# A change to a kernel

A Trainium2 kernel in raw Bass. Each change is traced through the code before it is run; then its result is given, and at the end why.

## The inputs

From the reference program:

~~~python
kernel_name = 'mk_lm_tower_d1_tok_ids2048_r4_fe0bb3'
~~~

The reference program's inputs, by name, type and shape:

~~~text
x: int32 [2, 1024]
L0_tok_hot_token_ids: int32 [8000]
L0_tok_hot_emb_w: float32 [8000, 512]
L0_tok_cold_emb_w: float32 [24000, 128]
L0_tok_proj_w: float32 [512, 128]
L0_attn_w_project: float32 [1536, 512]
L0_attn_w_out: float32 [512, 512]
L0_ffn_Wr: float32 [16, 512]
L0_ffn_bias: float32 [16]
L0_ffn_Wg: float32 [16, 512, 256]
L0_ffn_Wu: float32 [16, 512, 256]
L0_ffn_Wd: float32 [16, 256, 512]
L0_ffn_sWg: float32 [512, 256]
L0_ffn_sWu: float32 [512, 256]
L0_ffn_sWd: float32 [256, 512]
~~~

## The kernel

This version passes the check below. Parts that the changes do not touch are left out, as marked.

~~~python
from contextlib import ExitStack
import concourse.bass as bass
from concourse import mybir
F32 = mybir.dt.float32
F32R = mybir.dt.float32r
BF16 = mybir.dt.bfloat16
I32 = mybir.dt.int32
U32 = mybir.dt.uint32
ALU = mybir.AluOpType
ACT = mybir.ActivationFunctionType
AX = mybir.AxisListType
P = 128
VOCAB, NUM_HOT, NUM_COLD = 32000, 8000, 24000
BATCH, SEQ, D = 2, 1024, 512
T = BATCH * SEQ
NT = T // P
KC = D // P
LATENT = 128
HEADS, HD = 16, 32
GROUPS, GH = HEADS // 4, 4
ATT_SCALE = float(HD) ** -0.5
QT = SEQ // P
LN_EPS = 1e-5
E, TOPK, FF = 16, 2, 256
W_EPS = 1e-9
HI = VOCAB // 256
HOT_P, HOT_C = 125, 64
# ... lines 28 to 38 stand in the diff
class Chain:
    def __init__(self, eng, sem, start=0):
        self.eng, self.sem, self.n = eng, sem, start
    def __call__(self, ins):
        ins.then_inc(self.sem, 1)
        self.n = self.n + 1
        self.eng.wait_ge(self.sem, self.n)
def build(nc, a, out):
    ctx = ExitStack()
    with ctx:
        def sb(name, shape, dt=F32, where=ctx):
            return where.enter_context(nc.sbuf_tensor(name, shape, dt))
        def sem(name):
            return ctx.enter_context(nc.semaphore(name))
        ident = sb("ident", [P, P])
        ident_bf = sb("ident_bf", [P, P], BF16)
        tri_bf = sb("tri_bf", [P, P], BF16)
        ones_bf = sb("ones_bf", [P, P], BF16)
        mask_row = sb("mask_row", [P, QT * P], BF16)
        iota_bf = sb("iota_bf", [P, 256], BF16)
        half_neg = sb("half_neg", [P, 1])
        iota_e = sb("iota_e", [P, E])
        iota_p128 = sb("iota_p128", [P, T // P])
        iota_j = sb("iota_j", [P, TILES])
        iota_f = sb("iota_f", [P, P])
        tok_no1 = sb("tok_no1", [P, NT])
        upto_e = sb("upto_e", [P, E, E])
        psum = ctx.enter_context(nc.psum_tensor("psum", [P, 8, 512], F32))
        def bank(i, n=1):
            return psum[:, i:i + n, :].rearrange("p a n -> p (a n)")
        xn2_dram = nc.dram_tensor("xn2_scratch", [T, D], F32, kind="Internal").ap()
        h_dram = nc.dram_tensor("h_scratch", [T, D], F32, kind="Internal").ap()
        xnT = sb("xnT", [P, KC, T])
        tok_ctx = ExitStack()
        tk = lambda name, shape, dt=F32: sb(name, shape, dt, tok_ctx)
# ... lines 74 to 79 stand in the diff
        hot_f = tk("hot_f", [HOT_P, HOT_C])
        hot_wrap = tk("hot_wrap", [HOT_P, HOT_C])
        hot_hi = tk("hot_hi", [HOT_P, HOT_C])
        hot_lo = tk("hot_lo", [HOT_P, HOT_C])
        hot_i = tk("hot_i", [HOT_P, 2, HOT_C], I32)
        row64 = tk("row64", [HOT_P, 1])
        chunk1 = tk("chunk1", [HOT_P, HOT_C])
        tok_f = tk("tok_f", [P, NT])
        tok_wrap = tk("tok_wrap", [P, NT])
        tok_i = tk("tok_i", [P, 3, NT], I32)
        tok_hi = tk("tok_hi", [P, NT])
        tok_lo = tk("tok_lo", [P, NT])
        seen = tk("seen", [HI, 256])
        seen_n = tk("seen_n", [HI, 1])
        seen_b = tk("seen_b", [HI, 1], BF16)
        rank_i = tk("rank_i", [HI, 3, 256], I32)
        tab_a = tk("tab_a", [HI, 512], BF16)
        tab_b = tk("tab_b", [HI, 256], BF16)
        tab_c = tk("tab_c", [HI, 1], BF16)
        tok_oh = tk("tok_oh", [P, NT, HI], BF16)
        tok_ohT = tk("tok_ohT", [HI, NT, P], BF16)
        prod = tk("prod", [P, 2, 2, 256])
        below = tk("below", [P, NT])
        hot_no = tk("hot_no", [P, NT])
        tmp_a = tk("tmp_a", [P, NT])
        tmp_b = tk("tmp_b", [P, NT])
# ... lines 106 to 112 stand in the diff
        cold_lat = [cold_all[:, i, :] for i in range(NT)]
        cold_T = tk("cold_T", [P, 2, P])
        stats = tk("stats", [P, 2, 6])
        mv = tk("mv", [P, 2, 2])
        rstd = tk("rstd", [P, 2])
        xn = tk("xn", [P, 2, D])
        tok_ctx.close()
        attnT = sb("attnT", [P, GROUPS * T])
        att_ctx = ExitStack()
        ak = lambda name, shape, dt=F32: sb(name, shape, dt, att_ctx)
        w_unit = ak("w_unit", [P, KC, 3 * P])
        full = ak("full", [P, 2, 512])
        part_hi = ak("part_hi", [P, 2, SEQ], F32R)
        part_lo = ak("part_lo", [P, 2, SEQ], F32R)
        q_stack, k_stack, v_unit = [], [], []
        for b in range(BATCH):
            v_unit.append(ak(f"v_unit{b}", [P, QT, P]))
# ... lines 130 to 250 left out
        s_w = sem("unit_weights_loaded")
        s_fill = sem("projection_ready")
        s_fact = sem("projection_copied_by_act")
        s_fdve = sem("projection_copied_by_dve")
        s_hi = sem("high_parts_ready")
        s_lo = sem("low_parts_ready")
        s_stack = [sem(f"stacks_loaded{b}") for b in range(BATCH)]
        s_S = sem("scores_ready")
        s_M = sem("row_max_ready")
        s_E = sem("probs_ready")
        s_T = sem("probs_turned")
        s_Ca = sem("probsT_copied_by_act")
        s_Cd = sem("probsT_copied_by_dve")
        s_Zr = sem("z_reciprocal_ready")
        s_Z = sem("z_inverse_ready")
        s_PV = sem("heads_summed")
        s_ZR = sem("z_rows_ready")
        s_AT = sem("attnT_ready")
# ... lines 269 to 289 left out
        s_looked = sem("lookup_reduced")
# ... lines 291 to 296 left out
        s_h = sem("h_ready")
        s_hst = sem("h_stored")
# ... lines 299 to 302 left out
        s_xC = sem("xnT_ready")
        block = ctx.enter_context(nc.Block())
        BATCHES = 4
        PER = NT // BATCHES
        HEAD = 16
        STACKED = 16 * 8 * GH
        STEPS = QT * GH
        FILLS = 6
# ... lines 311 to 316 left out
        UCOPY = {e: sum(copier(*x) == e for x in banks) for e in ("act", "dve")}
        def bank_no(i, h, k):
            return banks.index((i, h, k))
        def copies(e, upto):
            return sum(copier(*x) == e for x in banks[:upto])
        def wait_bank_free(pe, u, n):
            m = n - 2
            x = banks[m % UB]
            v = u if m >= 0 else u - 1
            e = copier(*x)
            pe.wait_ge(s_Ca if e == "act" else s_Cd, HEAD + v * UCOPY[e] + copies(e, m % UB + 1))
        def load_w(sp, g):
            sp.dma_start(w_unit[:, :, :], a["wqkv"][g] if isinstance(g, int) else
                         a["wqkv"][bass.ds(g, 1), :, :, :].rearrange("o p k n -> (o p) k n")).then_inc(s_w, 16)
        def stack(sp, u, b, sides=(0, 1), first=False):
            if not first:
# ... lines 333 to 339 stand in the diff
                    for h in range(GH):
                        sp.dma_start(st[32 * r:32 * r + 32, h, :].bitcast(F32),
                                     src[32 * h:32 * h + 32, side, :].bitcast(F32)).then_inc(s_stack[b], 16)
        def att_sp(sp):
            def group(g, last):
                stack(sp, 2 * g + 1, 1)
                if not last:
                    sp.wait_ge(s_fill, HEAD + 2 * FILLS * (g + 1))
                    load_w(sp, g + 1)
                    stack(sp, 2 * g + 2, 0)
# ... lines 350 to 355 stand in the diff
            c = slice(half * 512, half * 512 + 512)
            pool.wait_ge(s_fact if side == 0 else s_fdve, HEAD + 3 * u + half + 1)
            if loaded is not None:
                pool.wait_ge(s_stack[1 - b], loaded)
            passed(pool)
            pool.tensor_copy(part_hi[:, side, c], full[:, side, :]).then_inc(s_hi, 1)
            pool.wait_ge(s_hi, HEAD + 4 * u + 2 * side + half + 1)
            pool.tensor_tensor(part_lo[:, side, c], full[:, side, :],
                               part_hi[:, side, c].bitcast(F32), ALU.subtract).then_inc(s_lo, 1)
        def att_pool(pool):
            def split(u, b, loaded):
                for side in range(2):
                    for half in range(2):
                        split_part(pool, u, b, side, half, loaded)
            def group(g, last):
                split(2 * g + 1, 1, STACKED * (g + 1))
# ... lines 372 to 376 left out
        def fill_evac(eng, who, u, f, b):
            src = bank(7)
            n = HEAD + FILLS * u + f + 1
            if f in (0, 1) and who == "act":
                eng.wait_ge(s_fill, n)
                eng.wait_ge(s_lo, HEAD + 4 * u + (f if f else -2))
                eng.activation(full[:, 0, :], src, ACT.Copy, scale=-ATT_SCALE).then_inc(s_fact, 1)
            if f in (2, 3) and who == "dve":
                eng.wait_ge(s_fill, n)
                eng.wait_ge(s_lo, HEAD + 4 * u + (3 if f == 3 else 0))
                eng.tensor_copy(full[:, 1, :], src).then_inc(s_fdve, 1)
            if f in (4, 5) and who == ("act", "dve")[f - 4]:
                eng.wait_ge(s_fill, n)
                eng.wait_ge(s_PV, HEAD + (u - 1) * QT)
                dst = v_unit[b][:, 4 * (f - 4):4 * (f - 4) + 4, :].rearrange("p a n -> p (a n)")
                if who == "act":
# ... lines 393 to 403 stand in the diff
                mm = pe.matmul(bank(7), w_unit[:, k, side * P:(side + 1) * P], xnT[:, k, t0:t0 + 512],
                               start=(k == 0), stop=(k == KC - 1), skip_group_check=True)
            else:
                t0 = b * SEQ + ((f - 4) * 4 + k) * P
                for c in range(KC):
                    mm = pe.matmul(bank(7)[:, k * P:(k + 1) * P], xnT[:, c, t0:t0 + P],
                                   w_unit[:, c, 2 * P:3 * P], start=(c == 0), stop=(c == KC - 1))
            if k == KC - 1:
                mm.then_inc(s_fill, 1)
        def att_pe(pe):
            def scores(u, b, n):
                i, h = n // GH, n % GH
                pe.wait_ge(s_E, HEAD + u * STEPS + n - 1)
                dst = bank(2 * (n % 2), 2)
                qs = q_stack[b][:, h, i * P:(i + 1) * P]
                for c0 in range(0, (i + 1) * P, 512):
# ... lines 420 to 422 left out
            def turn(u, n):
                i, h = n // GH, n % GH
                pe.wait_ge(s_E, HEAD + u * STEPS + n + 1)
# ... lines 426 to 432 left out
            def heads(u, b, i):
                last = bank_no(i, GH - 1, turned_banks(i) - 1) + 1
                for e, s in (("act", s_Ca), ("dve", s_Cd)):
                    pe.wait_ge(s, HEAD + u * UCOPY[e] + copies(e, last))
                pe.wait_ge(s_AT, HEAD + u * QT + i)
                for j in range(i + 1):
                    for h in range(GH):
                        pe.matmul(bank(6)[32 * h:32 * h + 32, 0:P], v_unit[b][:, j, 32 * h:32 * h + 32],
                                  probsT[i % 2][:, h, j * P:(j + 1) * P], start=(j == 0), stop=(j == i))
                pe.wait_ge(s_Z, HEAD + u * QT + i + 1)
                pe.transpose(bank(6)[:, P:2 * P], z_inv[:, i % 2, :, :].rearrange("p h d -> p (h d)"),
                             ident[:, :]).then_inc(s_PV, 1)
            def unit(u, b, g, prev, nxt):
                for n in range(STEPS):
                    if n + 1 < STEPS:
                        scores(u, b, n + 1)
                    elif nxt:
# ... lines 450 to 452 left out
                    elif prev:
                        turn(u - 1, STEPS - 1)
                    if nxt and 0 <= (n - 2) // 5 < FILLS and (n - 2) % 5 < KC:
                        fill_piece(pe, u + 1, 1 - b, (n - 2) // 5, (n - 2) % 5, 16 * (g + 1 + b))
                    if n % GH == 2:
                        if n > GH:
                            heads(u, b, n // GH - 1)
                        elif prev:
                            heads(u - 1, 1 - b, QT - 1)
            def first_scores(u, b, g):
                pe.wait_ge(s_stack[b], STACKED * (g + 1))
                pe.wait_ge(s_fact, HEAD + 3 * u + 3)
                pe.wait_ge(s_fdve, HEAD + 3 * u + 3)
# ... lines 466 to 475 left out
        def copy_turned(eng, who, u, n):
            i, h = n // GH, n % GH
            for k in range(turned_banks(i)):
# ... lines 479 to 485 left out
                if who == "act":
                    eng.copy(dst, src).then_inc(s_Ca, 1)
                else:
                    eng.tensor_copy(dst, src).then_inc(s_Cd, 1)
        def att_act(act):
            def exp(u, n):
                i, h = n // GH, n % GH
                act.wait_ge(s_M, HEAD + u * STEPS + n + 1)
# ... lines 494 to 498 left out
                act.wait_ge(s_Z, HEAD + u * QT + i - 1)
                act.activation(probs[n % PSLOTS][:, 0:(i + 1) * P], bank(2 * (n % 2), 2)[:, 0:(i + 1) * P], ACT.Exp,
                               bias=nmax[:, n % 4:n % 4 + 1], scale=-1.0,
                               accum_out=z_sum[:, i % 2, h:h + 1]).then_inc(s_E, 1)
            def z_row(u, i):
                act.wait_ge(s_PV, HEAD + u * QT + i + 1)
                act.wait_ge(s_AT, HEAD + u * QT + i - 1)
                act.copy(z_rows[:, i % 2, :], bank(6)[:, P:2 * P]).then_inc(s_ZR, 1)
            def unit(u, b, prev, nxt):
                for n in range(STEPS):
                    if n >= 2:
                        copy_turned(act, "act", u, n - 2)
                    elif prev:
                        copy_turned(act, "act", u - 1, STEPS + n - 2)
                    exp(u, n)
                    if nxt and (n - 2) % 5 == 4 % 5 and 0 <= (n - 2) // 5 - 0 < FILLS:
                        fill_evac(act, "act", u + 1, (n - 2) // 5 - 0, 1 - b)
                    if n % GH == 3:
                        if n > GH:
                            z_row(u, n // GH - 1)
                        elif prev:
# ... lines 520 to 529 left out
        def att_dve(dve):
            def row_max(u, n):
                i = n // GH
                dve.wait_ge(s_S, HEAD + u * STEPS + n + 1)
                dve.wait_ge(s_E, HEAD + u * STEPS + n - 3)
                dve.sem_inc(s_dpassed, 1)
                row = bank(2 * (n % 2), 2)[:, 0:(i + 1) * P]
                dve.tensor_tensor_reduce(out=row, in0=row, in1=mask_row[:, (QT - 1 - i) * P:QT * P], scale=1.0,
                                         scalar=3.0e38, op0=ALU.add, op1=ALU.min,
                                         accum_out=nmax[:, n % 4:n % 4 + 1]).then_inc(s_M, 1)
            def z_invert(u, i):
                dve.wait_ge(s_E, HEAD + u * STEPS + GH * i + GH)
                dve.wait_ge(s_PV, HEAD + u * QT + i - 1)
                dve.reciprocal(z_rec[:, i % 2, :], z_sum[:, i % 2, :]).then_inc(s_Zr, 1)
                dve.wait_ge(s_Zr, HEAD + u * QT + i + 1)
                dve.tensor_copy(z_inv[:, i % 2, :, :],
                                z_rec[:, i % 2, :].unsqueeze(2).to_broadcast([P, GH, HD])).then_inc(s_Z, 1)
            def normalize(u, b, i, g):
                dve.wait_ge(s_ZR, HEAD + u * QT + i + 1)
                dst = attnT[:, bass.ds(g * T + (b * SEQ + i * P), P)]
                dve.tensor_tensor(dst, bank(6)[:, 0:P], z_rows[:, i % 2, :], ALU.mult).then_inc(s_AT, 1)
            def unit(u, b, g, pg, nxt):
                for n in range(STEPS):
                    row_max(u, n)
                    if nxt and (n - 2) % 5 == 4 % 5 and 0 <= (n - 2) // 5 - 0 < FILLS:
                        fill_evac(dve, "dve", u + 1, (n - 2) // 5 - 0, 1 - b)
                    if n >= 2:
                        copy_turned(dve, "dve", u, n - 2)
                    elif pg is not None:
                        copy_turned(dve, "dve", u - 1, STEPS + n - 2)
                    if n % GH == 0:
                        if n:
                            z_invert(u, n // GH - 1)
                        elif pg is not None:
                            z_invert(u - 1, QT - 1)
                    if n % GH == 3:
                        if n > GH:
                            normalize(u, b, n // GH - 1, g)
                        elif pg is not None:
# ... lines 569 to 587 left out
        SHARED = NT
# ... lines 589 to 591 left out
        def moe_sp(sp):
            units = 2 * GROUPS
            sp.wait_ge(s_hst, 16 * NT)
            sp.wait_ge(s_fill, HEAD + FILLS * units)
            sp.wait_ge(s_stack[1], STACKED * GROUPS)
            sp.wait_ge(s_fact, HEAD + FILLS // 2 * units)
            sp.wait_ge(s_fdve, HEAD + FILLS // 2 * units)
# ... lines 599 to 607 left out
            sp.wait_ge(s_AT, ATT_DONE)
# ... lines 609 to 618 left out
            def ready(m, s):
                sp.wait_ge(s_wl[s], 32 * (m + 1))
                sp.sem_inc(s_wr, 1)
# ... lines 622 to 642 left out
        def moe_pool(pool):
            pool.wait_ge(s_wo, 16)
            for k in range(KC):
                pool.tensor_copy(wo_hi[:, k, :], wo[:, k, :]).then_inc(s_wohi, 1)
                pool.wait_ge(s_wohi, k + 1)
                pool.tensor_tensor(wo_lo[:, k, :], wo[:, k, :], wo_hi[:, k, :].bitcast(F32),
                                   ALU.subtract).then_inc(s_wolo, 1)
            def split_weights(c):
                w = (KC + 2) * D // NT
                part = lambda x: x.rearrange("p k n -> p (k n)")[:, c * w:(c + 1) * w]
                if c == 0:
                    pool.wait_ge(s_sw, 32)
                pool.tensor_copy(part(ws_hi[:, :, :]), part(ws_full[:, 0:KC + 2, :])).then_inc(s_wshi, 1)
                pool.wait_ge(s_wshi, c + 1)
                pool.tensor_tensor(part(ws_lo[:, :, :]), part(ws_full[:, 0:KC + 2, :]),
                                   part(ws_hi[:, :, :]).bitcast(F32), ALU.subtract).then_inc(s_wslo, 1)
            def split_rows(c):
# ... lines 660 to 668 left out
                pool.tensor_tensor(lo, src, hi.bitcast(F32), ALU.subtract).then_inc(s_xslo, 1)
# ... lines 670 to 713 left out
        def moe_act(act):
            def router_exp(q):
                r = slice(q * (NT // 2), (q + 1) * (NT // 2))
                act.wait_ge(s_shift, q + 1)
                act.activation(probs_e[:, r, :], logits[:, r, :], ACT.Exp).then_inc(s_exp, 1)
            def attention_high(c):
                if c >= 2:
                    act.wait_ge(s_op, c - 1)
                act.copy(at_hi[:, c % 2, :].rearrange("p (g n) -> p g n", g=GROUPS),
                         attn_tile(c)).then_inc(s_athi, 1)
            act.wait_ge(s_AT, ATT_DONE)
            for c in range(4):
                attention_high(c)
            for c in range(NT):
                act.wait_ge(s_x2T, c + 1)
                act.copy(xnT[:, :, c * P:(c + 1) * P],
# ... lines 730 to 740 left out
            def turn_copy(n, p):
# ... lines 742 to 744 left out
                act.copy(gated_T[:, p, :], bank(4 + p)[:, 0:FF]).then_inc(s_gC, 1)
            def turn_high(n):
# ... lines 747 to 749 left out
                act.copy(gs_hi[:, n % 2, :], bank(4 + n % 2)[:, 0:FF]).then_inc(s_gshi, 1)
# ... lines 751 to 754 left out
            def routed(m, s, first, added):
                n = SHARED + 2 * m + s
                q = 1 - s
                if first:
# ... lines 759 to 762 left out
                if not first:
                    y_scale(n - 1, q, added)
            def y_scale(n, q, added):
# ... lines 766 to 768 left out
                act.activation(y_sb[:, q, :], bank(6 + q), ACT.Copy,
                               scale=slot_w[:, bass.ds(n - SHARED, 1)]).then_inc(s_yc, 1)
# ... lines 771 to 780 left out
        def moe_dve(dve):
# ... lines 782 to 790 left out
            def norm2(c):
# ... lines 792 to 796 left out
                dve.tensor_scalar(xn2[:, s, :], acc[:, c, :], mv2[:, s, 0:1], rstd2[:, s:s + 1],
                                  ALU.subtract, ALU.mult).then_inc(s_xn2, 1)
# ... lines 799 to 805 left out
            def half_tiles(q):
                return slice(q * (NT // 2), (q + 1) * (NT // 2))
            def router_shift(q):
# ... lines 809 to 811 left out
                dve.tensor_tensor(logits[:, r, :], logits[:, r, :], over_e(row_red[:, r], NT // 2),
                                  ALU.subtract).then_inc(s_shift, 1)
            def router_probs(q):
# ... lines 815 to 818 left out
                step(dve.tensor_tensor(probs_e[:, r, :], probs_e[:, r, :], over_e(row_red[:, r], NT // 2), ALU.mult))
# ... lines 820 to 823 left out
            def attention_low(c):
                dve.wait_ge(s_athi, c + 1)
                if c == 0:
                    dve.wait_ge(s_AT, ATT_DONE)
# ... lines 828 to 830 left out
                dve.tensor_tensor(four[0], attn_tile(c), four[1].bitcast(F32), ALU.subtract).then_inc(s_atlo, 1)
# ... lines 832 to 847 left out
            def weights():
# ... lines 849 to 851 left out
                step(dve.tensor_tensor(w_top[:, :, :], top_v[:, :, 0:TOPK],
                                       w_sum[:, :].unsqueeze(2).to_broadcast([P, NT, TOPK]), ALU.mult))
# ... lines 854 to 858 left out
            def places():
# ... lines 860 to 866 left out
                step(dve.tensor_tensor(cmp_e[:, :, :], tiles_e[:, :].unsqueeze(1).to_broadcast(ee),
                                       upto_e[:, :, :], ALU.mult))
                step(dve.tensor_reduce(tiles_to[:, :], cmp_e[:, :, :], AX.X, ALU.add))
                step(dve.tensor_tensor(base_e[:, :], tiles_to[:, :], tiles_e[:, :], ALU.subtract))
                step(dve.tensor_scalar(base_e[:, :], base_e[:, :], float(P), None, ALU.mult))
                dve.tensor_copy(tiles_to_i[:, :], tiles_to[:, :]).then_inc(s_plan, 1)
            def choice_places():
# ... lines 874 to 876 left out
                for k in range(TOPK):
                    step(dve.tensor_tensor(pos_pick[:, :, :], oh_e[:, k, :, :], pos_all[:, :, :], ALU.mult))
# ... lines 879 to 889 left out
            def slot_onehots(n0, n1):
                for n in range(n0, n1):
# ... lines 892 to 896 left out
                    dve.tensor_scalar(slot_hi[:, r, 0, :], iota_j[:, :], pos_hlf[:, 0, k, c:c + 1],
                                      tok_no1[:, c:c + 1], ALU.is_equal, ALU.mult).then_inc(s_slot, 1)
                    dve.tensor_scalar(slot_hi[:, r, 1, :], iota_j[:, :], pos_hlf[:, 0, k, c:c + 1],
                                      w_top[:, c, k:k + 1], ALU.is_equal, ALU.mult).then_inc(s_slot, 1)
            def slot_tokens():
# ... lines 902 to 906 left out
                step(dve.tensor_scalar(slot_pad[:, :], slot_f[:, :], 0.0, pad_row[:, :], ALU.is_lt, ALU.mult))
                dve.tensor_tensor(slot_out[:, :], slot_pad[:, :], slot_f[:, :], ALU.add).then_inc(s_plan, 1)
            def gate(n, p):
# ... lines 910 to 912 left out
                dve.tensor_tensor(gated[:, p, :], silu_g[:, p, :], bank(2 + p)[:, FF:2 * FF],
                                  ALU.mult).then_inc(s_gated, 1)
            def turn_low(n):
                dve.wait_ge(s_gshi, n + 1)
                dve.tensor_tensor(gs_lo[:, n % 2, :], bank(4 + n % 2)[:, 0:FF], gs_hi[:, n % 2, :].bitcast(F32),
                                  ALU.subtract).then_inc(s_gC, 1)
# ... lines 919 to 946 left out
            def row_copy(m, s, first):
                dve.wait_ge(s_xT2, 2 * m + (s + 1))
                if not first:
# ... lines 950 to 965 left out
        def moe_pe(pe):
# ... lines 967 to 979 left out
            pe.wait_ge(s_AT, ATT_DONE)
# ... lines 981 to 1070 left out
            def turn_rows(m, s, first):
                pe.wait_ge(s_xg[s], 16 * (m + 1))
                if not first:
# ... lines 1074 to 1077 left out
            def routed(m, s, before, after):
                n = SHARED + 2 * m + s
                e = pe.value_load(tile_e_i[0:1, bass.ds(2 * m + s, 1)], min_val=0, max_val=E - 1)
                half = pe.snap(e % WRING)
# ... lines 1082 to 1085 left out
                rhs = lambda k: w_gu[:, bass.ds(half, 1), k, :].rearrange("p o n -> p (o n)")
# ... lines 1087 to 1098 left out
            def down_of(n, p, j, half):
# ... lines 1100 to 1104 left out
                for k in range(2):
                    mm = pe.matmul(bank(6 + p), gated_T[:, p, k * P:(k + 1) * P],
                                   w_dn[:, bass.ds(half, 1), k, :].rearrange("p o n -> p (o n)"), start=(k == 0),
# ... lines 1108 to 1118 left out
            routed(TILES // 2, 0, True, None)
            turn_gated(SHARED + LAST, 0)
            down_of(SHARED + LAST, 0, LAST, expert_half(LAST))
        @block.sync
        def _(sp):
            sp.dma_start(hot_ids[:, :], a["hot_ids"]).then_inc(s_in, 16)
            sp.dma_start(tok_ids[:, :], a["tok_ids"]).then_inc(s_tok, 16)
            sp.dma_start(projT[:, :], a["projT"]).then_inc(s_proj, 16)
            sp.wait_ge(s_zeros, 1)
            per = NT // ZERO_PARTS
            for k in range(ZERO_PARTS):
                sp.dma_start(hot_all[:, k * per:(k + 1) * per, :],
                             xn[:, 0, :].unsqueeze(1).to_broadcast([P, per, D])).then_inc(s_zero, 16)
            sp.dma_start(cold_all[:, :, :],
                         xn[:, 0, 0:LATENT].unsqueeze(1).to_broadcast([P, NT, LATENT])).then_inc(s_zero, 16)
            sp.wait_ge(s_table, 1)
            load_w(sp, 0)
# ... lines 1136 to 1150 stand in the diff
            pool.memset(ones_bf[:, :], 1.0).then_inc(s_const, 1)
            pool.memset(half_neg[:, :], -0.5).then_inc(s_const, 1)
            pool.iota(iota_bf[:, :], pattern=[[1, 256]], base=0, channel_multiplier=0,
                      allow_small_or_imprecise_dtypes=True).then_inc(s_const, 1)
            pool.iota(row64[:, :], pattern=[[0, 1]], base=0, channel_multiplier=HOT_C,
                      allow_small_or_imprecise_dtypes=True).then_inc(s_const, 1)
            pool.iota(chunk1[:, :], pattern=[[1, HOT_C]], base=1, channel_multiplier=0,
                      allow_small_or_imprecise_dtypes=True).then_inc(s_const, 1)
            for m, pattern, base, rows in (
                    (iota_e, [[1, E]], 0, 0), (iota_p128, [[P, T // P]], 0, 0), (iota_j, [[1, TILES]], 0, 0),
                    (iota_f, [[1, P]], 0, 0), (tok_no1, [[P, NT]], 1, 1)):
                pool.iota(m[:, :], pattern=pattern, base=base, channel_multiplier=rows,
                          allow_small_or_imprecise_dtypes=True).then_inc(s_moec, 1)
            pool.memset(upto_e[:, :, :], 1.0).then_inc(s_moec, 1)
            pool.wait_ge(s_moec, 6)
            pool.affine_select(out=upto_e[:, :, :], in_=upto_e[:, :, :], compare_op=ALU.is_ge, fill=0.0, base=0,
                               pattern=[[1, E], [-1, E]], channel_multiplier=0).then_inc(s_moec, 1)
# ... lines 1168 to 1172 left out
                               pattern=[[1, P]], channel_multiplier=-1).then_inc(s_const, 1)
            own = mask_row[:, (QT - 1) * P:QT * P]
            pool.affine_select(out=own, in_=own, compare_op=ALU.is_ge, fill=1e9, base=0,
                               pattern=[[-1, P]], channel_multiplier=1).then_inc(s_const, 1)
            pool.wait_ge(s_zero, 16 * (ZERO_PARTS + 1))
            for c in range(NT):
                pool.wait_ge(s_rows, c // PER + 1)
                pool.indirect_dma_start(
                    out=cold_lat[c][:, :], out_offset=None, in_=a["cold_emb"],
                    in_offset=bass.IndirectOffsetOnAxis(ap=cold_row[:, c:c + 1], axis=0),
                    bounds_check=NUM_COLD - 1, oob_is_err=False).then_inc(s_coldg[c], 16)
                pool.indirect_dma_start(
                    out=hot_vec[c][:, :], out_offset=None, in_=a["hot_emb"],
                    in_offset=bass.IndirectOffsetOnAxis(ap=hot_row[:, c:c + 1], axis=0),
                    bounds_check=NUM_HOT - 1, oob_is_err=False).then_inc(s_hotg[c], 16)
                if c >= LAG + 1:
# ... lines 1189 to 1203 stand in the diff
                act.wait_ge(s_ohhi, c + 1)
                act.activation(oh_hi_row[:, c, :], oh_hi[:, c, :], ACT.Copy,
                               scale=row_over_chunk[:, c:c + 1]).then_inc(s_row, 1)
            for k in range(2):
                act.wait_ge(s_tohT, k + 1)
                act.copy(tok_ohT[:, 8 * k:8 * k + 8, :].rearrange("p a n -> p (a n)"),
                         bank(2 + k).bitcast(BF16)[0:HI, :]).then_inc(s_tohC, 1)
            for c in range(NT + 3):
                if c < NT:
                    act.wait_ge(s_coldT, c + 1)
                    if c >= 2:
                        act.wait_ge(s_cvec, c - 1)
                    act.copy(cold_T[:, c % 2, :], bank(6 if c % 2 else 0)[:, 0:P]).then_inc(s_coldC, 1)
                if c >= 3:
                    t = c - 3
# ... lines 1219 to 1232 stand in the diff
            dve.tensor_scalar(row_over_chunk[:, :], row_over_chunk[:, :], row64[:, :], None,
                              ALU.mult).then_inc(s_ratio, 1)
            dve.wait_ge(s_in, 16)
            def split_ids(raw, f, wrap, ints, hi, lo, clamp):
                step(dve.tensor_copy(f[:, :], raw[:, :]))
                step(dve.tensor_scalar(wrap[:, :], f[:, :], 0.0, float(VOCAB), ALU.is_lt, ALU.mult))
                step(dve.tensor_tensor(f[:, :], f[:, :], wrap[:, :], ALU.add))
                if clamp:
                    step(dve.tensor_scalar(f[:, :], f[:, :], 0.0, float(VOCAB - 1), ALU.max, ALU.min))
                step(dve.tensor_copy(ints[:, 0, :], f[:, :]))
                step(dve.tensor_scalar(ints[:, 1, :], ints[:, 0, :], 255, None, ALU.bitwise_and))
                step(dve.tensor_copy(lo[:, :], ints[:, 1, :]))
                step(dve.tensor_scalar(ints[:, 0, :], ints[:, 0, :], 8, None, ALU.arith_shift_right))
                step(dve.tensor_copy(hi[:, :], ints[:, 0, :]))
            split_ids(hot_ids, hot_f, hot_wrap, hot_i, hot_hi, hot_lo, False)
            for c in range(HOT_C):
                dve.tensor_scalar(oh_hi[:, c, :], iota_bf[0:HOT_P, 0:HI], hot_hi[:, c:c + 1], float(c + 1),
                                  ALU.is_equal, ALU.mult).then_inc(s_ohhi, 1)
# ... lines 1251 to 1260 left out
            step(dve.tensor_scalar(seen[:, :], tb[0:HI, 0:256], 1.0, None, ALU.min))
            step(dve.tensor_reduce(seen_n[:, :], seen[:, :], AX.X, ALU.add))
            dve.tensor_copy(seen_b[:, :], seen_n[:, :]).then_inc(s_seen, 1)
            step(dve.tensor_scalar(tab_a[:, 256:512], tb[0:HI, 256:512], float(HOT_C * (HOT_P - 1)), None, ALU.min))
            step(dve.tensor_scalar(tab_b[:, :], tb[0:HI, 0:256], float(HOT_C), None, ALU.min))
            dve.wait_ge(s_base, 1)
            step(dve.tensor_copy(rank_i[:, 0, 0:1], bank(1)[0:HI, 0:1]))
            step(dve.tensor_scalar(rank_i[:, 1, 0:1], rank_i[:, 0, 0:1], 127, None, ALU.bitwise_and))
            step(dve.tensor_scalar(rank_i[:, 2, 0:1], rank_i[:, 0, 0:1], ~127, None, ALU.bitwise_and))
            step(dve.tensor_copy(tab_c[:, :], rank_i[:, 2, 0:1]))
            step(dve.tensor_tensor(seen[:, 0:1], seen[:, 0:1], rank_i[:, 1, 0:1], ALU.add))
            dve.tensor_copy(tab_a[:, 0:256], seen[:, :]).then_inc(s_tab, 1)
            def look_up(c):
                s = c % 2
                if c >= 2:
                    dve.wait_ge(s_looked, 2 * (c - 1))
# ... lines 1277 to 1283 stand in the diff
                dve.wait_ge(s_looked, 2 * (k + 1) * PER)
                step(dve.tensor_scalar(tmp_a[:, r], hot_no[:, r], 0.0, SKIP, ALU.is_equal, ALU.mult))
                step(dve.tensor_tensor(tmp_a[:, r], tmp_a[:, r], hot_no[:, r], ALU.add))
                dve.tensor_scalar(hot_row[:, r], tmp_a[:, r], -1.0, None, ALU.add).then_inc(s_dve, 1)
                step.n += 1
                step(dve.tensor_tensor(tmp_b[:, r], tok_f[:, r], below[:, r], ALU.subtract))
                step(dve.tensor_scalar(tmp_b[:, r], tmp_b[:, r], 0.0, float(NUM_COLD - 1), ALU.max, ALU.min))
                step(dve.tensor_scalar(tmp_a[:, r], hot_no[:, r], 0.0, SKIP, ALU.is_gt, ALU.mult))
                dve.tensor_tensor(cold_row[:, r], tmp_a[:, r], tmp_b[:, r], ALU.add).then_inc(s_rows, 1)
            def embed(c):
                s = c % 2
                dve.wait_ge(s_cvec, c + 1)
                dve.wait_ge(s_hotg[c], 16)
                hv = hot_vec[c]
                dve.tensor_tensor(hv[:, :], hv[:, :], bank(5 if s else 1), ALU.add).then_inc(s_h, 1)
                dve.wait_ge(s_h, c + 1)
                step(dve.bn_stats(stats[:, s, :], hv[:, :]))
                step(dve.bn_aggr(mv[:, s, :], stats[:, s, :]))
                dve.tensor_scalar(mv[:, s, 1:2], mv[:, s, 1:2], LN_EPS, None, ALU.add).then_inc(s_var, 1)
            def norm(c):
                s = c % 2
                dve.wait_ge(s_rstd, c + 1)
                if c >= 2:
# ... lines 1307 to 1323 stand in the diff
        def _(pe):
            for s in (s_S, s_T, s_fill, s_PV):
                pe.sem_inc(s, HEAD)
            pe.wait_ge(s_const, 9)
            for c in range(HOT_C):
                pe.wait_ge(s_ohlo, c + 1)
                pe.matmul(bank(0)[0:HI, 0:256], oh_hi[:, c, :], oh_lo[:, c, :],
                          start=(c == 0), stop=(c == HOT_C - 1), skip_group_check=True)
                pe.wait_ge(s_row, c + 1)
                mm = pe.matmul(bank(0)[0:HI, 256:512], oh_hi_row[:, c, :], oh_lo[:, c, :],
                               start=False, stop=(c == HOT_C - 1), skip_group_check=True)
            mm.then_inc(s_table, 1)
            for k in range(2):
                pe.wait_ge(s_toh, 8 * k + 8)
                for c in range(8):
                    mm = pe.transpose(bank(2 + k).bitcast(BF16)[0:HI, c * P:(c + 1) * P], tok_oh[:, 8 * k + c, :],
                                      ident_bf[:, :])
                mm.then_inc(s_tohT, 1)
            pe.wait_ge(s_seen, 1)
            pe.matmul(bank(1)[0:HI, 0:1], tri_bf[0:HI, 0:HI], seen_b[:, :], start=True,
# ... lines 1344 to 1358 stand in the diff
                    pe.wait_ge(s_coldg[c], 16)
                    if c >= 2:
                        pe.wait_ge(s_coldC, c - 1)
                    pe.transpose(bank(6 if c % 2 else 0)[:, 0:P], cold_lat[c][:, :],
                                 ident[:, :]).then_inc(s_coldT, 1)
                if 1 <= c <= NT:
# ... lines 1365 to 1371 stand in the diff
                              stop=True).then_inc(s_cvec, 1)
                if c >= 3:
                    t = c - 3
                    pe.wait_ge(s_xn, t + 1)
                    if t >= 2:
                        pe.wait_ge(s_xC, t - 1)
                    for k in range(KC):
# ... lines 1379 to 1388 stand in the diff
def layouts(f):
    import numpy as np
    c = np.ascontiguousarray
    def gate_up(wg, wu):
        return c(np.concatenate([wg, wu], -1).reshape(-1, KC, P, D).transpose(0, 2, 1, 3))
    def down(wd):
        return c(wd.reshape(-1, FF // P, P, D).transpose(0, 2, 1, 3))
    return {
        "tok_ids": c(f["x"].reshape(NT, P).T),
        "hot_ids": c(f["L0_tok_hot_token_ids"].reshape(HOT_P, HOT_C)),
        "hot_emb": c(f["L0_tok_hot_emb_w"]),
        "cold_emb": c(f["L0_tok_cold_emb_w"]),
        "projT": c(f["L0_tok_proj_w"].T),
        "wqkv": c(f["L0_attn_w_project"].reshape(3, GROUPS, P, KC, P).transpose(1, 4, 3, 0, 2)
                  .reshape(GROUPS, P, KC, 3 * P)),
        "woT": c(f["L0_attn_w_out"].T.reshape(KC, P, D).transpose(1, 0, 2)),
# ... lines 1405 to 1411 left out
def kernel(**inputs):
# ... lines 1413 to 1423 left out
    return r.results[0]["out_0"][:T].reshape(BATCH, SEQ, D)
~~~

## The check

Each version is built for the chip and then run in the instruction-level simulator with its race detector on. The run must end, and the outputs must be finite and agree with the reference within bounds. A version can fail by a data race, a semaphore race, a deadlock, NaN or inf, wrong values, a read of memory that it has not written, or a refusal by the build. The simulator fills memory that was never written with NaN and refuses most reads of bytes that still belong to an earlier tile.

## Change 1, to the kernel above

~~~diff
--- before.py
+++ after.py
@@ -28,11 +28,12 @@
 SKIP = 100000.0
 TILES = TOPK * T // P + E - 1
 WRING = 4
-LAG = 4
+LAG = 1
+EARLY_LOOKS = 12
+FIRST_FILL = {7: 0, 8: 2, 9: 4, 11: 1, 12: 3, 13: 5}
 SPLIT0 = 5
 SLOT_RING = 6
 SLOT0 = 6
-FILL0 = NT // BATCH + 3
 PSLOTS = 2
 GATHER_AHEAD = 4
 ZERO_PARTS = 4
@@ -74,6 +75,7 @@
         oh_hi = tk("oh_hi", [HOT_P, HOT_C, HI], BF16)
         oh_hi_row = tk("oh_hi_row", [HOT_P, HOT_C, HI], BF16)
         oh_lo = tk("oh_lo", [HOT_P, HOT_C, 256], BF16)
+        tk("stack_room", [P, HOT_C * 256 - HOT_C * 2], BF16)
         row_over_chunk = tk("row_over_chunk", [HOT_P, HOT_C])
         hot_ids = tk("hot_ids", [HOT_P, HOT_C], I32)
         tok_ids = tk("tok_ids", [P, NT], I32)
@@ -106,7 +108,6 @@
         hot_row = tk("hot_row", [P, NT], I32)
         cold_row = tk("cold_row", [P, NT], I32)
         projT = tk("projT", [LATENT, D])
-        tk("stack_room", [P, HOT_C * 256 - HOT_C * 2], BF16)
         hot_all = tk("hot_all", [P, NT, D])
         cold_all = tk("cold_all", [P, NT, LATENT])
         hot_vec = [hot_all[:, i, :] for i in range(NT)]
@@ -333,7 +334,7 @@
                 sp.wait_ge(s_S, HEAD + (u - 1) * STEPS)
             for side in sides:
                 st = (q_stack, k_stack)[side][b]
-                sp.wait_ge(s_lo, HEAD + 4 * u + 2 * side + 2)
+                sp.wait_ge(s_lo, HEAD + (3 + side if first else 4 * u + 2 * side + 2))
                 for r in range(4):
                     low = r % 2 if side == 0 else r // 2
                     src = part_lo if low else part_hi
@@ -350,6 +351,8 @@
             with sp.Fori(0, GROUPS - 1) as g:
                 group(g, False)
             group(GROUPS - 1, True)
+        def look_bank(c):
+            return bank(4 if c % 2 == 0 else 5 if c < EARLY_LOOKS else 7)
         def passed(pool):
             pool.sem_inc(s_passed, 1)
         def split_part(pool, u, b, side, half, loaded):
@@ -393,11 +396,54 @@
                     eng.copy(dst, src).then_inc(s_fact, 1)
                 else:
                     eng.tensor_copy(dst, src).then_inc(s_fdve, 1)
+        def first_high(act, c):
+            f = FIRST_FILL[c]
+            n = list(FIRST_FILL.values()).index(f)
+            side, half = f // 2, f % 2
+            cols = slice(half * 512, half * 512 + 512)
+            act.wait_ge(s_fill, HEAD + n + 1)
+            if side == 0:
+                act.activation(part_hi[:, 0, cols], bank(7), ACT.Copy, scale=-ATT_SCALE).then_inc(s_hi, 1)
+            elif side == 1:
+                act.copy(part_hi[:, 1, cols], bank(7)).then_inc(s_hi, 1)
+            elif half == 0:
+                act.copy(v_unit[0][:, 0:4, :].rearrange("p a n -> p (a n)"), bank(7)).then_inc(s_fact, 1)
+        def first_low(dve, c):
+            f = FIRST_FILL[c]
+            n = list(FIRST_FILL.values()).index(f)
+            side, half = f // 2, f % 2
+            cols = slice(half * 512, half * 512 + 512)
+            if side < 2:
+                dve.wait_ge(s_hi, HEAD + 2 * half + side + 1)
+                if side == 0:
+                    dve.scalar_tensor_tensor(out=part_lo[:, 0, cols], in0=bank(7), scalar=-ATT_SCALE,
+                                             in1=part_hi[:, 0, cols].bitcast(F32), op0=ALU.mult,
+                                             op1=ALU.subtract).then_inc(s_lo, 1)
+                else:
+                    dve.tensor_tensor(part_lo[:, 1, cols], bank(7), part_hi[:, 1, cols].bitcast(F32),
+                                      ALU.subtract).then_inc(s_lo, 1)
+            elif half == 1:
+                dve.wait_ge(s_fill, HEAD + n + 1)
+                dve.tensor_copy(v_unit[0][:, 4:8, :].rearrange("p a n -> p (a n)"), bank(7)).then_inc(s_fdve, 1)
+        def first_piece(pe, c):
+            f = FIRST_FILL[c]
+            pe.wait_ge(s_w, 16)
+            pe.wait_ge(s_xC, 4 * (f % 2) + 4)
+            if f == 0:
+                pe.wait_ge(s_looked, 2 * NT)
+            elif f == 1:
+                pe.wait_ge(s_fact, HEAD + 3)
+            else:
+                pe.wait_ge(s_lo, HEAD + {2: 1, 4: 2, 3: 3, 5: 4}[f])
+            for k in range(KC):
+                fill_products(pe, 0, f, k)
         def fill_piece(pe, u, b, f, k, loads):
             if k == 0:
                 pe.wait_ge(s_w, loads)
                 copied, count = ((s_fdve, 0), (s_fact, 1), (s_fact, 2), (s_fdve, 1), (s_fdve, 2), (s_fact, 3))[f]
                 pe.wait_ge(copied, HEAD + 3 * u + count)
+            fill_products(pe, b, f, k)
+        def fill_products(pe, b, f, k):
             if f < 4:
                 side, half = f // 2, f % 2
                 t0 = b * SEQ + half * 512
@@ -1136,15 +1182,12 @@
             for c in range(NT):
                 sp.wait_ge(s_h, c + 1)
                 sp.dma_start(h_dram[c * P:(c + 1) * P, :], hot_vec[c][:, :]).then_inc(s_hst, 16)
-                if c == NT - LAG:
+                if c == NT - 4:
                     stack(sp, 0, 0, (0,), first=True)
-            stack(sp, 0, 0, (1,), first=True)
             att_sp(sp)
             moe_sp(sp)
         @block.gpsimd
         def _(pool):
-            for s in (s_lo, s_hi):
-                pool.sem_inc(s, HEAD)
             pool.memset(xn[:, 0, :], 0.0).then_inc(s_zeros, 1)
             for m, v in ((ident, 0.0), (ident_bf, 0.0), (tri_bf, 1.0), (mask_row, 0.0)):
                 pool.memset(m[:, :], v).then_inc(s_pool, 1)
@@ -1189,15 +1232,13 @@
                     inv_std(pool, c - LAG - 1)
             for c in range(NT - LAG - 1, NT):
                 inv_std(pool, c)
-                if c < NT - 1:
-                    half = c - NT + LAG + 1
-                    split_part(pool, 0, 0, half // 2, half % 2, None)
             att_pool(pool)
             moe_pool(pool)
         @block.scalar
         def _(act):
-            for s in (s_E, s_Ca, s_fact, s_ZR):
+            for s in (s_E, s_Ca, s_fact, s_ZR, s_hi):
                 act.sem_inc(s, HEAD)
+            act.sem_inc(s_fact, 2)
             act.wait_ge(s_const, 9)
             act.wait_ge(s_ratio, 1)
             for c in range(HOT_C):
@@ -1219,14 +1260,17 @@
                     act.wait_ge(s_xT, t + 1)
                     act.copy(xnT[:, :, t * P:(t + 1) * P],
                              bank(2 + t % 2).rearrange("p (k n) -> p k n", k=KC)).then_inc(s_xC, 1)
-                if 0 <= c - FILL0 < FILLS:
-                    fill_evac(act, "act", 0, c - FILL0, 0)
+                if c in FIRST_FILL:
+                    first_high(act, c)
+                if c == 14:
+                    stack(act, 0, 0, (1,), first=True)
             att_act(act)
             moe_act(act)
         @block.vector
         def _(dve):
-            for s in (s_M, s_Cd, s_Zr, s_Z, s_AT, s_fdve):
+            for s in (s_M, s_Cd, s_Zr, s_Z, s_AT, s_fdve, s_lo):
                 dve.sem_inc(s, HEAD)
+            dve.sem_inc(s_fdve, 2)
             step = Chain(dve, s_dve)
             dve.wait_ge(s_const, 5)
             step(dve.reciprocal(row_over_chunk[:, :], chunk1[:, :]))
@@ -1277,7 +1321,7 @@
                 dve.wait_ge(s_look, c + 1)
                 for part, test, total in ((0, ALU.is_le, below), (1, ALU.is_equal, hot_no)):
                     dve.scalar_tensor_tensor(out=prod[:, s, part, :], in0=iota_bf[:, :], scalar=tok_lo[:, c:c + 1],
-                                             in1=bank(4 + s)[:, 256 * part:256 * part + 256], op0=test,
+                                             in1=look_bank(c)[:, 256 * part:256 * part + 256], op0=test,
                                              op1=ALU.mult, accum_out=total[:, c:c + 1]).then_inc(s_looked, 1)
             def row_numbers(k):
                 r = slice(k * PER, (k + 1) * PER)
@@ -1307,17 +1351,21 @@
                     dve.wait_ge(s_xT, c - 1)
                 dve.tensor_scalar(xn[:, s, :], hot_vec[c][:, :], mv[:, s, 0:1], rstd[:, s:s + 1],
                                   ALU.subtract, ALU.mult).then_inc(s_xn, 1)
-            for k in range(BATCHES):
+            for k in range(EARLY_LOOKS // PER):
                 for c in range(k * PER, (k + 1) * PER):
                     look_up(c)
                 row_numbers(k)
             for c in range(NT + 1):
+                if c - 1 in FIRST_FILL:
+                    first_low(dve, c - 1)
                 if c < NT:
                     embed(c)
                 if c >= 1:
                     norm(c - 1)
-                if 0 <= c + 1 - FILL0 < FILLS:
-                    fill_evac(dve, "dve", 0, c + 1 - FILL0, 0)
+                if 1 <= c <= NT - EARLY_LOOKS:
+                    look_up(EARLY_LOOKS + c - 1)
+                if c == NT - EARLY_LOOKS:
+                    row_numbers(BATCHES - 1)
             att_dve(dve)
             moe_dve(dve)
         @block.tensor
@@ -1344,15 +1392,17 @@
                       stop=True).then_inc(s_base, 1)
             pe.wait_ge(s_tab, 1)
             pe.wait_ge(s_tohC, 2)
-            for c in range(NT):
+            def look(c):
                 if c >= 2:
                     pe.wait_ge(s_looked, 2 * (c - 1))
-                b = bank(4 + c % 2)
+                b = look_bank(c)
                 oh = tok_ohT[:, c, :]
                 pe.matmul(b, oh, tab_a[:, :], start=True, stop=False, skip_group_check=True)
                 pe.matmul(b[:, 256:512], oh, tab_b[:, :], start=False, stop=False, skip_group_check=True)
                 pe.matmul(b[:, 0:1], oh, tab_c[:, :], start=False, stop=True,
                           skip_group_check=True).then_inc(s_look, 1)
+            for c in range(EARLY_LOOKS):
+                look(c)
             pe.wait_ge(s_proj, 16)
             for c in range(NT + 3):
                 if c < NT:
@@ -1365,7 +1415,7 @@
                     t = c - 1
                     pe.wait_ge(s_coldC, t + 1)
                     if t == 1:
-                        pe.wait_ge(s_looked, 2 * NT)
+                        pe.wait_ge(s_looked, 2 * EARLY_LOOKS)
                     if t >= 2:
                         pe.wait_ge(s_h, t - 1)
                     pe.matmul(bank(5 if t % 2 else 1), cold_T[:, t % 2, :], projT[:, :], start=True,
@@ -1379,10 +1429,10 @@
                         mm = pe.transpose(bank(2 + t % 2)[:, k * P:(k + 1) * P], xn[:, t % 2, k * P:(k + 1) * P],
                                           ident[:, :])
                     mm.then_inc(s_xT, 1)
-                if 0 <= c - FILL0 < FILLS:
-                    pe.wait_ge(s_xC, NT // BATCH)
-                    for k in range(KC):
-                        fill_piece(pe, 0, 0, c - FILL0, k, 16)
+                if 1 <= c <= NT - EARLY_LOOKS:
+                    look(EARLY_LOOKS + c - 1)
+                if c in FIRST_FILL:
+                    first_piece(pe, c)
             pe.wait_ge(s_xC, NT)
             att_pe(pe)
             moe_pe(pe)
~~~

### Trace

1. The hunks, in order.
   - Constants: `LAG` 4→1; `EARLY_LOOKS`=12 and the `FIRST_FILL` map are new; `FILL0` goes.
   - `stack_room` moves from after `projT` to after `oh_lo`.
   - `stack`: the first `s_lo` wait becomes HEAD+3+side.
   - `look_bank` is new: banks 4, 5, 7.
   - `first_high`, `first_low`, `first_piece` and `fill_products` are new, over bank 7, `part_hi`, `part_lo`, `v_unit[0]`, `s_hi`, `s_lo`, `s_fact`, `s_fdve`.
   - SP: side-0 stack at c==12; side 1 leaves SP.
   - Pool: loses the HEAD increments of `s_lo`/`s_hi` and four `split_part` calls.
   - ACT: `s_hi` HEAD, `s_fact` +2, `first_high`, side-1 stack at c=14.
   - DVE: `s_lo` HEAD, `s_fdve` +2, late `look_up`, `first_low`.
   - PE: 12 early looks, four late ones, `first_piece`; the t==1 wait becomes 24.

2. LAG. Pool at c=2 runs `inv_std(0)`, at c=15 `inv_std(13)`; the tail `range(14, 16)` runs 14 and 15. All 16 occur once. Can Pool block DVE? `pool.wait_ge(s_rows, c // PER + 1)` needs 4 first at c=12. Pool has then done `inv_std(9)`, so DVE can run through norm(9). Row batch 3 is produced at DVE c=4. No cycle.

3. Late looks. PE c=1 issues look 12 (bank 4) with `s_looked`≥22; c=2 look 13 (bank 7), ≥24; c=3 look 14 (bank 4), ≥26; c=4 look 15 (bank 7), ≥28. DVE runs look_up 12 to 15 at c=1 to 4. DVE c=1 first needs `s_cvec` 2, from PE c=2, whose t==1 matmul waits `s_looked` 24, met before DVE's embedding loop. PE c=3 waits `s_xn` 1, from norm(0) at DVE c=1, and then `s_looked` 26, also from c=1. PE c=4 needs 28, from DVE c=2. Each reader trails within reach.

4. PSUM reuse by looks. Bank 5 last holds look 11, reduced at `s_looked` 24, which guards `cold_T` product t=1 into bank 5. Bank 4 look 14 waits 26, so look 12 is read. Bank 7 look 15 waits 28, so look 13 is read. First fill f=0 has `pe.wait_ge(s_looked, 2 * NT)`=32, which covers look 15. The bank question ends there.

5. First fills, with HEAD=16. Order of f is 0,2,4,1,3,5, so `s_fill` reaches 17 to 22. ACT waits exactly n+1. `s_hi`: f=0→17, f=2→18, f=1→19, f=3→20. DVE waits 2*half+side+1 above HEAD: 17, 18, 19, 20 for the same order. `s_lo` follows 17 to 20.
   - PE overwrites bank 7: f=2 needs lo 17; f=4 lo 18; f=1 needs `s_fact` 19 (16+2+ACT copy of f=4); f=3 lo 19; f=5 lo 20.
   - DVE reads the bank after ACT by way of `s_hi`, so the two engines never share it at once.

6. Does this deadlock? PE c=7 needs `s_xC` 4, from ACT c=6. PE c=8 needs lo 17, given at the top of DVE c=8; DVE c=7 needs `s_cvec` 8, issued earlier in PE c=8. PE c=11 needs `s_xC` 8 (ACT c=10) and `s_fact` 19 (ACT c=9). PE c=12 needs lo 19, after DVE c=11, whose `s_cvec` 12 comes earlier in PE c=12. PE c=13 is alike. ACT c=14 needs lo 20, from the top of DVE c=13; DVE c=12 needs `s_cvec` 13, already issued in PE c=13. SP at c==12 waits `s_h` 13 and lo 19, both before or in DVE c=12. No cycle closes.

7. Stack contents. Side 0 is complete when f=1's low part lands (lo 19 = HEAD+3); side 1 at lo 20 = HEAD+4. Each low increment follows its high increment, so both source tensors are complete. The two queues add 256 each; `s_stack[0]` is waited at the full 512 by PE and Pool. The Trainium skill page on DMA says only the full count means landed; here the full total of all transfers is required.

8. Handover to unit 1. `fill_piece` f=0 waits `s_fdve` 19 = 16+2+f=5's copy. `first_scores` waits 19 on both, covering both halves of `v_unit[0]`. Pool unit 1 waits `s_fact` 20, then `s_hi` 21 after its own increment over ACT's 20. The `fill_evac` guard HEAD+4-2=18 is met, and `full` had no unit-0 user. Moved HEAD increments sit at the start of ACT and DVE.

9. Operands. `scalar_tensor_tensor` takes one PSUM input and one SBUF input, and the PSUM page permits one PSUM tensor. It computes -scale*x - high, matching the ACT high. ACT reads PSUM and writes SBUF; `stack(act, ...)` is an HWDGE issue, legal on ACT.

10. Overlay. From the start of the token region: `oh_hi` and `oh_hi_row` take 32000 bytes, `oh_lo` ends at 64768, `stack_room` at 97280. `attnT` ends at 32768, `w_unit` 38912, `full` 43008, `part_hi` 51200, `part_lo` 59392, `v_unit0` 63488. Thus every c=7 to 13 write lies in dead `oh_lo`, whose last PE read precedes `s_table`. The stack declarations are not printed. If they follow both v units, q0 is 67584 to 83968 and k0 ends at 100352, reaching about 3 KiB of id tiles. Their last use is batch 3 at DVE c=4, before `s_lo` 20. The region total is unchanged, as one tile merely moves.

11. Removed calls. Each `split_part` also ran `passed(pool)`, so `s_passed` ends four lower than before. Does any wait need those four? No printed line waits on `s_passed`; `s_hi` already says more for data. Unprinted lines, such as 599 to 607, could hold one, and that would hang. This stays open and is the main risk.

12. Slot reuse of `mv`/`rstd`: embed(c) writes slot c%2 after norm(c-2), which waited `s_rstd`, so Pool is done with it. `prod` keeps its `s_looked` guard.

13. Weighing. No printed line gives a fault. The riskiest new access is bank 7 shared by late looks and early fills, closed by `pe.wait_ge(s_looked, 2 * NT)` and the `s_lo`/`s_fact` waits of `first_piece`. The lowered `s_passed` count leaves some chance of a hang. A pass is the forecast.

Verdict before the run: it passes the check (chance of passing: 71 in 100).

### Result

The version failed with a data race.

~~~text
RaceCondition: Single-core race (core 0)
WRITE(probsT0) without proper synchronization with prior op READ(hot_all) that updates h_stored to 224, but this WRITE only waited on h_stored >= 208. The prior op is SDMA packets on HWDGE queue of SP (qSPDynamicHW) engines 0,1,2,3,4,5,6,7,8,9,10,11,12,13,14,15 (#38 on engine 0).
Prior Instruction I-107 :  SP DMACopy wait:S[h_ready]>=14 out=[dt.float32@h_scratch_set+851968:[[512, 128], [1, 512]]] in=[dt.float32@hot_all_set+6656:[[8192, 128], [1, 512]]] queue=qSPDynamicHW mode=Copy oob_is_err=True cce_op=AluOpType.bypass single_packet=False ant_dge_precooked=True  update:S[h_stored]+=16
Current Instruction I-1848 : ACT TensorCopy wait:S[heads_summed]>=15 out=[dt.float32@probsT0_set+1792:[[3584, 128], [1, 128]]] in=[dt.float32@psum_set+2048:[[4096, 128], [1, 128]]]  update:S[probsT_copied_by_act]++1
~~~

## Trying a fix

The prior op is SP's store of `hot_vec[13]` (`hot_all` offset 6656 = 13*512), which brings `h_stored` to 224. The current op is ACT's unit-0 write of `probsT0`, whose chain proves only 208 = 16*13. Before the change, side 1 of `stack` followed all 16 stores on SP, so the full `s_stack[0]` count implied their reads were done. Change 1 issues side 1 from `act`; SP's remaining side 0 follows store 12, leaving stores 13 to 15 uncovered. A repair can wait for `s_hst` at 16*NT before attention reuses the bytes. PE, before `att_pe`, is the right place: scores release ACT's and DVE's writes, and fills release Pool's splits and SP's next stack, so one wait covers them all. A wait in ACT alone would miss the others.

~~~diff
--- before.py
+++ after.py
@@ -1435,4 +1435,5 @@
                     first_piece(pe, c)
             pe.wait_ge(s_xC, NT)
+            pe.wait_ge(s_hst, 16 * NT)
             att_pe(pe)
             moe_pe(pe)
~~~

The count 256 covers stores 13, 14 and 15, and `s_S`, `s_T` and `s_fill` carry it to the later writers. SP reaches these stores without attention: its stack at c == 12 needs only `s_lo` 19, from the early fills, so no cycle forms. `moe_sp` already waits for the same total, and no space is added. The remaining risk is a later fault hidden by this one, such as an unprinted wait on the lowered `s_passed` count. Chance of passing: 81 in 100.

The patched version passed the check.

The pass confirms that waiting for `h_stored` 256 in PE closes the race, and that no unprinted wait hangs on the lowered `s_passed` count; the patched version was not run on a chip. The patch cures the fault and keeps the change. In exchange, PE's attention work now begins only after the last stores have landed. The try's sentence "A wait in ACT alone would miss the others" says too much: each `turn` waits on `s_E`, so such a wait would also come before DVE's copies of turned rows. It would not order DVE's first two `row_max` steps, released by `s_S`. Separate waits before `att_act`, `att_dve` and `att_sp` are another place. That PE releases every later writer rests partly on left-out lines.

## Why change 1 failed

The rule is that a write over bytes which an earlier DMA reads must be ordered after those reads. Against SP's stores, as here, a compute engine's write needs a wait that implies they are done; a later DMA's write may instead be ordered by following them in the same rings. `hot_all` and the attention tiles share bytes after `tok_ctx.close()`.

Settled ordering gives the former protection: within one queue of one DMA engine, a later packet's write comes after an earlier packet's read. The full count of a later SP transfer therefore covered the earlier stores on the engines it used. The DMA skill page says the same of a later descriptor's completion; nothing printed gives that across SP's and ACT's queues. A chip could store overwritten rows to `h_scratch`; not run.

The trace in hindsight. Step 7 is right about the stack contents but stopped short: "the full total of all transfers is required" treated `s_stack[0]` only as proof that stack data landed. It never asked what else the removed SP line, `stack(sp, 0, 0, (1,), first=True)`, ordered.

Step 10 stopped the overlay at k0 and checked id tiles, never `hot_all`, whose DMA reads can outlive DVE's use. In the failing version no printed attention code before `moe_sp` waits on `s_hst`, so searching that semaphore would have exposed the gap. Step 13's "No printed line gives a fault" was false.

Step 11's worry about `s_passed` did not come true: the patched version keeps the same reduced count of increments and ends, so no wait needed the removed four. The bank 7 sequence of steps 4 to 6 recounts correctly.

To carry over. When a DMA moves from one issuing queue to another, list the earlier DMAs on the old queue whose completed reads its semaphore implied. Check that the reads of each such buffer are still ordered before its bytes are reused.
